# A change to a kernel

A Trainium2 kernel in raw Bass. Each change is traced through the code before it is run; then its result is given, and at the end why.

## The inputs

From the reference program:

~~~python
kernel_name = 'mk_gnn_preln_d2_gnn_r64_512ac5'
~~~

The reference program's inputs, by name, type and shape:

~~~text
x: float32 [100000, 128]
src: int32 [25000]
dst: int32 [25000]
edge_attr_128: float32 [25000, 128]
L0_gnn_msg_W1: float32 [384, 128]
L0_gnn_msg_b1: float32 [128]
L0_gnn_msg_W2: float32 [128, 128]
L0_gnn_msg_b2: float32 [128]
L0_gnn_upd_W1: float32 [256, 128]
L0_gnn_upd_b1: float32 [128]
L0_gnn_upd_W2: float32 [128, 128]
L0_gnn_upd_b2: float32 [128]
L0_gnn_ln_gamma: float32 [128]
L0_gnn_ln_beta: float32 [128]
L1_gnn_u: float32 [64, 128]
L1_gnn_W1a: float32 [256, 256]
L1_gnn_b1a: float32 [256]
L1_gnn_W1b: float32 [256, 128]
L1_gnn_b1b: float32 [128]
L1_gnn_W2a: float32 [384, 256]
L1_gnn_b2a: float32 [256]
L1_gnn_W2b: float32 [256, 128]
L1_gnn_b2b: float32 [128]
~~~

## The kernel

This version passes the check below. Parts that the changes do not touch are left out, as marked.

~~~python
from contextlib import ExitStack
import concourse.bass as bass
from concourse import mybir
F32 = mybir.dt.float32
BF16 = mybir.dt.bfloat16
I32 = mybir.dt.int32
ALU = mybir.AluOpType
ACT = mybir.ActivationFunctionType
P = 128
TILES = 4
GROUP = TILES * P
LN_EPS = 1e-5
NO_ROW = 1 << 20
class At:
    def __init__(self, turn, slot, per):
        self.turn, self.slot, self.per = turn, slot, per
    @staticmethod
    def number(i, per):
        return At(i // per, i % per, per)
    def __add__(self, lag):
        return At(self.turn + (self.slot + lag) // self.per, (self.slot + lag) % self.per, self.per)
    @property
    def index(self):
        return self.turn * self.per + self.slot
    @property
    def done(self):
        return self.turn * self.per + (self.slot + 1)
    def ring(self, n):
        return self.slot % n
    def uses(self, n, each=1):
        return self.turn * (self.per // n * each) + (self.slot // n + 1) * each
    def inside(self, groups):
        return not isinstance(self.turn, int) or 0 <= self.index < groups
    def quarter(self):
        return self.slot % 4, At(self.turn, self.slot // 4, self.per // 4)
def steps(eng, body, first, end, loop_turns, per):
    a, b = loop_turns
    if b > a:
        for i in range(first, a * per):
            body(At.number(i, per))
        with eng.Fori(a, b) as turn:
            for slot in range(per):
                body(At(turn, slot, per))
    for i in range(b * per if b > a else first, end):
        body(At.number(i, per))
def ring_landed(g, n, dmas=1):
    return g.uses(n, 16 * dmas)
def build(nc, x, edge_attr_T, src_cols, dst_cols, next_cols, dst_rows, prev_rows,
          bias_columns, bias_rows_f, free_rows, msg_W1, msg_W2, upd_W1, upd_W2, W1a, W1b, W2a, W2b, out):
    n_nodes, D = x.shape
    NG = -(-n_nodes // GROUP)
    EG = src_cols.shape[0]
    n_edges = EG * GROUP
    assert D == P and NG > 12 and EG >= 8
    x1_table = nc.dram_tensor("x1_scratch", [n_nodes + n_edges, D], F32, kind="Internal").ap()
    x1, x1_edge = x1_table[0:n_nodes, :], x1_table[n_nodes:n_nodes + n_edges, :]
    MAP_COLS = -(-n_nodes // P)
    row_map = nc.dram_tensor("row_map_scratch", [P * MAP_COLS, 1], I32, kind="Internal").ap()
    edge_row_d = nc.dram_tensor("edge_row_scratch", [EG, P, TILES], I32, kind="Internal").ap()
    src_row_d = nc.dram_tensor("src_row_scratch", [EG, P, TILES], I32, kind="Internal").ap()
    same_d = nc.dram_tensor("same_scratch", [EG, GROUP], F32, kind="Internal").ap()
    rcount_d = nc.dram_tensor("rcount_scratch", [EG, GROUP], F32, kind="Internal").ap()
    counts_d = nc.dram_tensor("counts_scratch", [2, EG, GROUP], BF16, kind="Internal").ap()
    rowidx_d = nc.dram_tensor("rowidx_scratch", [EG, P, TILES], I32, kind="Internal").ap()
    carry_d = nc.dram_tensor("carry_scratch", [3, EG + 1], F32, kind="Internal").ap()
    ctx = ExitStack()
    with ctx:
        def sb(name, shape, dt=F32):
            return ctx.enter_context(nc.sbuf_tensor(name, shape, dt))
        def sem(name):
            return ctx.enter_context(nc.semaphore(name))
        def sems(prefix, names):
            return {n: sem(f"{prefix}_{n}") for n in names.split()}
        def slot_sems(name, n):
            return [sem(f"{name}{k}") for k in range(n)]
# ... lines 76 to 113 left out
        def take(n):
            n_taken[0] += n
            return room[n_taken[0] - n:n_taken[0]]
# ... lines 117 to 126 left out
        a_mT, a_sum, a_uT = take(1), take(2), take(1)
        a_t, a_that, a_scaled, a_new, a_same = take(1), take(1), take(1), take(1), take(1)
        n_taken[0] = 0
        b_xs, b_xd, b_xb, b_new = take(4), take(4), take(4), take(4)
# ... lines 131 to 139 left out
        class Norms:
            def __init__(self, name):
                def two(what, *shape):
                    return [sb(f"{name}_{what}{k}", [P, 12, *shape]) for k in range(2)]
                self.stats = two("stats", 6)
                self.both, self.diff, self.sq = two("both"), two("diff"), two("sq")
                self.mean, self.sumsq, self.sd, self.rstd, self.shift = (
                    two("mean"), two("sumsq"), two("sd"), two("rstd"), two("shift"))
        node_norms, edge_norms = Norms("nn"), Norms("en")
        bank = [ctx.enter_context(nc.psum_tensor(f"bank{k}", big, F32)) for k in range(8)]
        hT_ps, v0_ps, v1_ps, o_ps, d_ps = bank[0:5]
# ... lines 151 to 154 left out
        L = sems("lists", "idx idx_out count ends_out ends_in carry carry_out carry_in rcount rcount_out")
        W = sems("folded", "pe dve rows_in")
        N = sems("n", "stats link var sd norms xn hT_ps hT u_ps uT d_ps t that scaled xb x1 "
                      "x1n h1T_ps h1T v0_ps v1_ps v0T v1T o_ps out")
        n_x_in, n_x1_stored, n_out_stored = slot_sems("n_x_in", 4), slot_sems("n_x1_stored", 8), slot_sems("n_out_stored", 2)
        A = sems("a", "stats t_stats link var sd norms xsn xdn s_ps d_ps sT dT m_ps mT sum u_ps uT o_ps xb t that scaled new")
# ... lines 161 to 166 left out
        B = sems("b", "stats link var sd norms xsn xdn s_ps d_ps sT dT m_ps mT z_ps zT sum agg u_ps uT o_ps xb new")
        b_src_in, b_scattered, b_outidx_in = (slot_sems(f"b_{w}", 4) for w in ("src_in", "scattered", "outidx_in"))
        b_idx_in, b_xd_in, b_attr_in, b_same_in = (slot_sems(f"b_{w}_in", n) for w, n in (("idx", 4), ("xd", 4), ("attr", 2), ("same", 2)))
        N_WEIGHT_DMAS = 9
        N_COL_DMAS = 2
        MAP_TURNS = -(-EG // 4)
        A_STEPS = (-8, max(NG + 9, 4 * (EG + 2), 8 * MAP_TURNS + 2 * (EG + 1)))
        A_LOOP = (2, min((NG - 4) // 8, (EG - 2) // 2))
        SET_STEPS, SET_LOOP = (0, 8 * MAP_TURNS), (2, min(A_LOOP[1], (EG - 1) // 4))
        GET_STEPS, GET_LOOP = (8 * MAP_TURNS, A_STEPS[1]), (MAP_TURNS + 1, min(A_LOOP[1], MAP_TURNS + (EG - 1) // 4))
        B_STEPS, B_LOOP = (-4, EG + 3), (1, (EG - 4) // 4)
        def all_landed(eng, slots, groups, dmas=1):
            for k, s in enumerate(slots):
                eng.wait_ge(s, 16 * dmas * len(range(k, groups, len(slots))))
        def first_phase_done(eng):
            eng.wait_ge(N["out"], NG)
            eng.wait_ge(A["new"], EG)
            all_landed(eng, n_x1_stored, NG)
            all_landed(eng, n_out_stored, NG)
            all_landed(eng, a_stored, EG)
        def wait_all(eng, pairs):
            for _, count_ in pairs:
                if not isinstance(count_, int):
                    eng.lower_val(count_)
            eng.wait_ge(ident_ready, 2)
            for semaphore, count_ in pairs:
                eng.wait_ge(semaphore, count_)
        NO_LOOP = (0, 0)
        def map_group(i):
            return At(i.turn, i.slot // 2, 4)
        def last_group(g):
            return isinstance(g.turn, int) and g.index == NG - 1
        def node_rows(t, g):
            rows = t[n_nodes - GROUP:n_nodes, :] if last_group(g) else t[bass.ds(g.index * GROUP, GROUP), :]
            return rows.rearrange("(p j) f -> p (j f)", p=P)
        def edge_rows(t, g):
            return t[bass.ds(g.index * GROUP, GROUP), :].rearrange("(j p) f -> p j f", p=P)
        def tiles(t):
            return t[:, :].rearrange("p (j f) -> p j f", j=TILES)
        def tile(t, j):
            return t[:, j * P:(j + 1) * P]
        def list_row(t, g):
            return t[bass.ds(g.index, 1), :].broadcast_to([P, GROUP])
        def idx_cols(t, g):
            return t[bass.ds(g.index, 1), :, :].rearrange("o p j -> (o p) j")
        block = ctx.enter_context(nc.Block())
        @block.sync
        def _(sp):
            def list_loads():
                sp.dma_start(cols[:, :], bias_columns).then_inc(bias_cols_in, 16)
                sp.dma_start(bias_f[:, :, :], bias_rows_f.rearrange("(o b) f -> o b f", o=1)).then_inc(bias_cols_in, 16)
                sp.dma_start(dstc[:, :, :], dst_cols.rearrange("g p j -> p g j")).then_inc(edge_lists_in, 16)
                sp.dma_start(nextc[:, :, :], next_cols.rearrange("g p j -> p g j")).then_inc(edge_lists_in, 16)
                sp.dma_start(dstr, dst_rows).then_inc(edge_lists_in, 16)
                sp.dma_start(prevr, prev_rows).then_inc(edge_lists_in, 16)
# ... lines 222 to 232 left out
                    sp.dma_start(edge_row_d.rearrange("g p j -> p g j"), edge_row[:, :, :]).then_inc(L["idx_out"], 16)
                    sp.wait_ge(L["idx_out"], 48)
                    sp.wait_ge(L["count"], 2)
                    sp.dma_start(carry_d[0:1, 0:EG].rearrange("o g -> g o"), count[:, GROUP - 1:GROUP]).then_inc(L["ends_out"], 16)
                    sp.dma_start(carry_d[1:2, 0:EG].rearrange("o g -> g o"), through[:, GROUP - 1:GROUP]).then_inc(L["ends_out"], 16)
                    sp.wait_ge(L["ends_out"], 32)
                    sp.dma_start(ends[:, 0, :], carry_d[0:1, 0:EG]).then_inc(L["ends_in"], 16)
                    sp.dma_start(ends[:, 1, :], carry_d[1:2, 0:EG]).then_inc(L["ends_in"], 16)
                if i == 2:
                    sp.wait_ge(L["carry"], 2)
                    sp.dma_start(carry_d[2:3, :], carries[:, :]).then_inc(L["carry_out"], 16)
                    sp.wait_ge(L["carry_out"], 16)
                    sp.dma_start(carry_in[:, :], carry_d[2:3, 0:EG].rearrange("o g -> g o")).then_inc(L["carry_in"], 16)
                    sp.wait_ge(W["dve"], 8)
                    for k in range(6):
                        sp.dma_start(msg_upd_rows[k:k + 1, :], msg_upd_parts[:, k % 3, :]).then_inc(W["rows_in"], 16)
                if i == 4:
                    sp.wait_ge(L["rcount"], 3)
                    sp.dma_start(counts_d[0], counts_hi).then_inc(L["idx_out"], 16)
                    sp.dma_start(counts_d[1], counts_lo).then_inc(L["idx_out"], 16)
                    sp.wait_ge(L["idx_out"], 80)
                if i == 6:
                    sp.wait_ge(L["rcount"], 5)
                    sp.dma_start(rcount_d, rcount).then_inc(L["rcount_out"], 16)
            def step(i):
                g = i + 3
                if g.inside(NG):
                    if (g + -4).inside(NG):
                        sp.wait_ge(N["xb"], (g + -4).done)
                        sp.wait_ge(N["xn"], (g + -4).done)
                    sp.dma_start(n_x[g.ring(4)][:, :], node_rows(x, g)).then_inc(n_x_in[g.ring(4)], 16)
                if isinstance(i.turn, int):
                    list_stores(i.index)
                q, e = i.quarter()
                f = e + 2
                if q == 0 and f.inside(EG):
                    r = f.ring(2)
                    if (f + -2).inside(EG):
                        sp.wait_ge(a_xs_in[r], ring_landed(f + -2, 2, TILES))
                        sp.wait_ge(a_xd_in[r], ring_landed(f + -2, 2, TILES))
                    sp.dma_start(srcidx[r][:, :], idx_cols(src_cols, f)).then_inc(a_idx_in[r], 16)
                    sp.dma_start(dstidx[r][:, :], idx_cols(dst_cols, f)).then_inc(a_idx_in[r], 16)
                f = e
                if q == 1 and f.inside(EG):
                    if (f + -1).inside(EG):
                        sp.wait_ge(A["sum"], (f + -1).done)
                    sp.dma_start(a_same[0][:, :], list_row(same_d, f)).then_inc(a_same_in[0], 16)
                f = e + -1
                if q == 0 and f.inside(EG):
                    if (f + -1).inside(EG):
                        wait_all(sp, [(A["u_ps"], (f + -1).done)])
                    for part in range(2):
                        sp.dma_start(a_counts[3 * part:3 * part + 3, :],
                                     counts_d[part][bass.ds(f.index, 1), :].broadcast_to([3, GROUP])).then_inc(a_counts_in, 16)
                f = e + -2
                if q == 2 and f.inside(EG):
                    sp.wait_ge(A["new"], f.done)
                    sp.dma_start(edge_rows(x1_edge, f), tiles(a_new[0])).then_inc(a_stored[0], 16)
                f = e + 1
                if q == 3 and f.inside(EG):
                    r = f.ring(2)
                    if (f + -2).inside(EG):
                        sp.wait_ge(A["m_ps"], (f + -2).done)
                    sp.dma_start(a_attrT[r][:, :], edge_attr_T[:, bass.ds(f.index * GROUP, GROUP)]).then_inc(a_attr_in[r], 16)
                g = i + -3
                if g.inside(NG):
                    sp.wait_ge(N["x1"], g.done)
                    if last_group(g):
                        p = g + -1
                        sp.wait_ge(n_x1_stored[p.ring(8)], ring_landed(p, 8))
                    sp.dma_start(node_rows(x1, g), n_x1[g.ring(8)][:, :]).then_inc(n_x1_stored[g.ring(8)], 16)
                g = i + -8
                if g.inside(NG):
                    sp.wait_ge(N["out"], g.done)
                    if last_group(g):
                        p = g + -1
                        sp.wait_ge(n_out_stored[p.ring(2)], ring_landed(p, 2))
                    sp.dma_start(node_rows(out, g), n_out[g.ring(2)][:, :]).then_inc(n_out_stored[g.ring(2)], 16)
            def map_set_loads(m):
                r = m.ring(2)
                if (m + -2).inside(EG):
                    wait_all(sp, [(map_set[r], ring_landed(m + -2, 2, TILES))])
                sp.dma_start(map_idx[r][:, :], idx_cols(rowidx_d, m)).then_inc(map_set_in[r], 16)
                sp.dma_start(map_rows[r][:, :], idx_cols(edge_row_d, m)).then_inc(map_set_in[r], 16)
            def map_set_step(i):
                step(i)
                m = map_group(i)
                if isinstance(m.turn, int) and m.index == 0 and i.slot == 0:
                    map_set_loads(m)
                if i.slot % 2 == 0 and (m + 1).inside(EG):
                    map_set_loads(m + 1)
            def map_get_step(i):
                step(i)
                m = map_group(i) + (1 - 4 * MAP_TURNS)
                if i.slot % 2 == 0 and m.inside(EG):
                    r = m.ring(2)
                    if (m + -2).inside(EG):
                        wait_all(sp, [(map_got[r], ring_landed(m + -2, 2, TILES))])
                    sp.dma_start(map_idx[r][:, :], idx_cols(src_cols, m)).then_inc(map_get_in[r], 16)
                m = map_group(i) + (-1 - 4 * MAP_TURNS)
                if i.slot % 2 == 0 and m.inside(EG):
                    r = m.ring(2)
                    wait_all(sp, [(map_got[r], ring_landed(m, 2, TILES))])
                    sp.dma_start(idx_cols(src_row_d, m), map_rows[r][:, :]).then_inc(map_stored[r], 16)
            steps(sp, step, A_STEPS[0], -2, NO_LOOP, 8)
            list_loads()
            steps(sp, step, -2, SET_STEPS[0], NO_LOOP, 8)
            steps(sp, map_set_step, *SET_STEPS, SET_LOOP, 8)
            all_landed(sp, map_set, EG, TILES)
            sp.dma_start(map_idx[0][:, :], idx_cols(src_cols, At.number(0, 4))).then_inc(map_get_in[0], 16)
            steps(sp, map_get_step, *GET_STEPS, GET_LOOP, 8)
# ... lines 344 to 380 left out
        def _(pe):
            def transpose4(ps, src):
                for j in range(TILES):
                    last = pe.transpose(tile(ps, j), tile(src, j), ident[:, :])
                return last
            def product(ps, weights, h, parts):
                for k, (row, part) in enumerate(parts):
                    last = pe.matmul(ps[:, :], weights[:, row, h * P:(h + 1) * P], part[:, :],
                                     start=(k == 0), stop=(k == len(parts) - 1))
                return last
            def rows_product(ps, bias, parts, weights):
                if bias is not None:
                    pe.matmul(ps[:, :], ones3[:, :], bias_rows[:, bias, :], start=True, stop=False)
                for j in range(TILES):
                    for h, part in enumerate(parts):
                        last_of = h == len(parts) - 1
                        last = pe.matmul(tile(ps, j), tile(part, j), weights[:, h, :], start=(bias is None and h == 0),
                                         stop=(last_of and (bias is None or j == TILES - 1)))
                return last
# ... lines 400 to 478 left out
            pe.wait_ge(b2a_ready, 1)
            steps(pe, step, 0, 1, NO_LOOP, 8)
            pe.wait_ge(W["dve"], 1)
            pe.matmul(bank[7][:, 2 * P:3 * P], msg_W2T[:, :], upd_W1s[:, 1, :], start=True, stop=True)
            pe.matmul(bank[7][0:1, 3 * P:4 * P], cols[:, MSG_B2:MSG_B2 + 1], upd_W1s[:, 1, :], start=True, stop=True
                      ).then_inc(W["pe"], 1)
            steps(pe, step, 1, A_STEPS[1], A_LOOP, 8)
            def edge_step(i):
                ta_ps, tb_ps, z_ps, d_ps = bank[0:4]
                m_ps, u_ps = bank[4:6], bank[6:8]
                g = i
                if g.inside(EG):
                    r = g.ring(2)
                    pe.wait_ge(B["sT"], g.done)
                    pe.wait_ge(b_attr_in[r], ring_landed(g, 2))
                    product(m_ps[0], W1as, 0, [(0, b_sT[r]), (1, b_attrT[r])])
                    product(m_ps[1], W1as, 1, [(0, b_sT[r]), (1, b_attrT[r])]).then_inc(B["m_ps"], 1)
                g = i + -1
                if g.inside(EG):
                    r = g.ring(2)
                    pe.wait_ge(B["dT"], g.done)
                    pe.wait_ge(B["agg"], g.done)
                    product(u_ps[0], W2as, 0, [(0, b_dT[r]), (1, b_agg[r])])
                    product(u_ps[1], W2as, 1, [(0, b_dT[r]), (1, b_agg[r])]).then_inc(B["u_ps"], 1)
                g = i
                if g.inside(EG):
                    r = g.ring(2)
                    pe.wait_ge(B["mT"], g.done)
                    product(z_ps, W1bs, 0, [(0, b_mT[0][r]), (1, b_mT[1][r])]).then_inc(B["z_ps"], 1)
                g = i + 1
                if g.inside(EG):
                    r = g.ring(2)
                    pe.wait_ge(B["xsn"], g.done)
                    transpose4(ta_ps, b_xsn[r]).then_inc(B["s_ps"], 1)
                    pe.wait_ge(B["xdn"], g.done)
                    transpose4(tb_ps, b_xdn[r]).then_inc(B["d_ps"], 1)
                g = i + -1
                if g.inside(EG):
                    r = g.ring(2)
                    if (g + -1).inside(EG):
                        pe.wait_ge(B["new"], (g + -1).done)
                    pe.wait_ge(B["uT"], g.done)
                    rows_product(d_ps, None, [b_uT[0][r], b_uT[1][r]], W2bs).then_inc(B["o_ps"], 1)
            first_phase_done(pe)
            steps(pe, edge_step, *B_STEPS, B_LOOP, 4)
        @block.scalar
        def _(act):
            def relu(out_, in_, bias=None):
                if bias is None:
                    return act.activation(out_[:, :], in_[:, :], ACT.Relu)
                return act.activation(out_[:, :], in_[:, :], ACT.Relu, bias=bias)
            def col(k):
                return cols[:, k:k + 1]
            def root(norms, r):
                return act.activation(norms.sd[r][:, :], norms.sumsq[r][:, :], ACT.Sqrt, bias=eps[:, :], scale=1.0 / D)
            def norm(norms, r, stream, dst, src):
                for j in range(TILES):
                    c = stream * TILES + j
                    last = act.activation(tile(dst, j), tile(src, j), ACT.Identity,
                                          bias=norms.shift[r][:, c:c + 1], scale=norms.rstd[r][:, c:c + 1])
                return last
            act.dma_start(free_b[:, :, :], free_rows.rearrange("(o k) f -> o k f", o=1).broadcast_to([P, 3, P])
                          ).then_inc(weights_in, 16)
            for dst, src in ((upd_W1s, upd_W1), (upd_W2s, upd_W2), (W2as, W2a), (W2bs, W2b),
                             (msg_W1s, msg_W1), (msg_W2s, msg_W2), (W1as, W1a), (W1bs, W1b)):
                act.dma_start(dst[:, :, :], src.rearrange("(k p) n -> p k n", p=P)).then_inc(weights_in, 16)
            act.wait_ge(const_ready, 5)
            def step(i):
                q, e = i.quarter()
                g = i + -6
                if g.inside(NG):
                    act.wait_ge(N["v0_ps"], g.done)
                    relu(n_v0T[g.ring(2)], v0_ps, b2a_full[:, 0:1]).then_inc(N["v0T"], 1)
                    act.wait_ge(N["v1_ps"], g.done)
                    relu(n_v1T[g.ring(2)], v1_ps, b2a_full[:, 1:2]).then_inc(N["v1T"], 1)
                f = e + -1
                if q == 1 and f.inside(EG):
                    act.wait_ge(A["u_ps"], f.done)
                    relu(a_uT[0], a_ps[2], col(UPD_B1)).then_inc(A["uT"], 1)
                g = i + -5
                if g.inside(NG):
                    act.wait_ge(N["h1T_ps"], g.done)
                    relu(n_h1T[g.ring(2)], hT_ps).then_inc(N["h1T"], 1)
                g = i
                if g.inside(NG):
                    act.wait_ge(N["u_ps"], g.done)
                    relu(n_uT[g.ring(2)], v0_ps, col(UPD_B1)).then_inc(N["uT"], 1)
                b = i + 1
                if b.inside(NG + 5):
                    act.wait_ge(N["norms"], b.done)
                g = i + -2
                if g.inside(NG):
                    if (g + -2).inside(NG):
                        act.wait_ge(N["scaled"], (g + -2).done)
                    norm(node_norms, b.ring(2), 1, n_that[g.ring(2)], n_t[g.ring(2)]).then_inc(N["that"], 1)
                g = i + -4
                if g.inside(NG):
                    if (g + -2).inside(NG):
                        act.wait_ge(N["h1T_ps"], (g + -2).done)
                    norm(node_norms, b.ring(2), 2, n_x1n[g.ring(2)], n_x1[g.ring(8)]).then_inc(N["x1n"], 1)
                b = i + 2
                if b.inside(NG + 5):
                    act.wait_ge(N["var"], b.done)
                    root(node_norms, b.ring(2)).then_inc(N["sd"], 1)
                g = i + 1
                if g.inside(NG):
                    act.wait_ge(N["hT_ps"], g.done)
                    relu(n_hT[g.ring(2)], hT_ps).then_inc(N["hT"], 1)
                f = e
                if q == 2 and f.inside(EG):
                    act.wait_ge(A["m_ps"], f.done)
                    if (f + -1).inside(EG):
                        act.wait_ge(A["sum"], (f + -1).done)
                    relu(a_mT[0], a_ps[0], col(MSG_B1)).then_inc(A["mT"], 1)
                f = e + -2
                if q == 0 and f.inside(EG):
                    act.wait_ge(A["norms"], e.done)
                    if (f + -1).inside(EG):
                        act.wait_ge(A["scaled"], (f + -1).done)
                    norm(edge_norms, e.ring(2), 2, a_that[0], a_t[0]).then_inc(A["that"], 1)
                b = e + 1
                if q == 3 and b.inside(EG + 2):
                    act.wait_ge(A["var"], b.done)
                    root(edge_norms, b.ring(2)).then_inc(A["sd"], 1)
                f = e
                if q == 1 and f.inside(EG):
                    act.wait_ge(A["s_ps"], f.done)
                    relu(a_sT[0], a_ps[0]).then_inc(A["sT"], 1)
                    act.wait_ge(A["d_ps"], f.done)
                    relu(a_dT[f.ring(2)], a_ps[1]).then_inc(A["dT"], 1)
            steps(act, step, A_STEPS[0], 0, NO_LOOP, 8)
            act.wait_ge(bias_cols_in, 16 * N_COL_DMAS)
            act.wait_ge(b2a_ready, 1)
            steps(act, step, 0, A_STEPS[1], A_LOOP, 8)
            def edge_step(i):
                ta_ps, tb_ps, z_ps, d_ps = bank[0:4]
                m_ps, u_ps = bank[4:6], bank[6:8]
                g = i
                if g.inside(EG):
                    r = g.ring(2)
                    act.wait_ge(B["m_ps"], g.done)
                    relu(b_mT[0][r], m_ps[0], col(B1A))
                    relu(b_mT[1][r], m_ps[1], col(B1A + 1)).then_inc(B["mT"], 1)
                g = i + -1
                if g.inside(EG):
                    r = g.ring(2)
                    act.wait_ge(B["u_ps"], g.done)
                    relu(b_uT[0][r], u_ps[0], b2a_full[:, 0:1])
                    relu(b_uT[1][r], u_ps[1], b2a_full[:, 1:2]).then_inc(B["uT"], 1)
                g = i
                if g.inside(EG):
                    r = g.ring(2)
                    act.wait_ge(B["z_ps"], g.done)
                    if (g + -2).inside(EG):
                        act.wait_ge(B["sum"], (g + -2).done)
                    act.activation(b_zT[r][:, :], z_ps[:, :], ACT.Identity, bias=col(B1B)).then_inc(B["zT"], 1)
                g = i + 2
                if g.inside(EG):
                    act.wait_ge(B["var"], g.done)
                    root(edge_norms, g.ring(2)).then_inc(B["sd"], 1)
                g = i + 1
                if g.inside(EG):
                    r = g.ring(2)
                    act.wait_ge(B["s_ps"], g.done)
                    relu(b_sT[r], ta_ps).then_inc(B["sT"], 1)
                    act.wait_ge(B["d_ps"], g.done)
                    relu(b_dT[r], tb_ps).then_inc(B["dT"], 1)
            first_phase_done(act)
            steps(act, edge_step, *B_STEPS, B_LOOP, 4)
        @block.vector
        def _(dve):
            def stats(norms, r, stream, src):
                for j in range(TILES):
                    last = dve.bn_stats(norms.stats[r][:, stream * TILES + j, :], tile(src, j))
                return last
            def variances(norms, r, link, n):
                s = norms.stats[r]
                dve.tensor_tensor(norms.diff[r][:, :], s[:, :, 1], s[:, :, 4], ALU.subtract).then_inc(link, 1)
                dve.tensor_tensor(norms.both[r][:, :], s[:, :, 2], s[:, :, 5], ALU.add)
                dve.wait_ge(link, 3 * n - 2)
                dve.scalar_tensor_tensor(out=norms.sq[r][:, :], in0=norms.diff[r][:, :], scalar=D / 4.0,
                                         in1=norms.diff[r][:, :], op0=ALU.mult, op1=ALU.mult).then_inc(link, 1)
                dve.scalar_tensor_tensor(out=norms.mean[r][:, :], in0=norms.diff[r][:, :], scalar=-0.5, in1=s[:, :, 1],
                                         op0=ALU.mult, op1=ALU.add)
                dve.wait_ge(link, 3 * n - 1)
                return dve.tensor_tensor(norms.sumsq[r][:, :], norms.sq[r][:, :], norms.both[r][:, :], ALU.add)
            def invert(norms, r, link, n):
                dve.reciprocal(norms.rstd[r][:, :], norms.sd[r][:, :]).then_inc(link, 1)
                dve.wait_ge(link, 3 * n)
                return dve.scalar_tensor_tensor(out=norms.shift[r][:, :], in0=norms.mean[r][:, :], scalar=-1.0,
                                                in1=norms.rstd[r][:, :], op0=ALU.mult, op1=ALU.mult)
            def norm(norms, r, stream, dst, src):
                for j in range(TILES):
                    c = stream * TILES + j
                    last = dve.tensor_scalar(tile(dst, j), tile(src, j), norms.mean[r][:, c:c + 1],
                                             norms.rstd[r][:, c:c + 1], ALU.subtract, ALU.mult)
                return last
            for norms in (node_norms, edge_norms):
                for r in range(2):
                    dve.memset(norms.stats[r][:, :, :], 0.0).then_inc(const_ready, 1)
# ... lines 679 to 712 left out
            def step(i):
# ... lines 714 to 719 left out
                if g.inside(NG):
                    norm(node_norms, b.ring(2), 0, n_xn[g.ring(4)], n_x[g.ring(4)]).then_inc(N["xn"], 1)
                if q == 0 and e.inside(EG + 2):
                    dve.wait_ge(A["sd"], e.done)
                    invert(edge_norms, e.ring(2), A["link"], e.done).then_inc(A["norms"], 1)
                if q == 1 and e.inside(EG):
                    if (e + -1).inside(EG):
                        dve.wait_ge(A["s_ps"], (e + -1).done)
                    norm(edge_norms, e.ring(2), 0, a_xsn[0], a_xs[e.ring(2)]).then_inc(A["xsn"], 1)
                    norm(edge_norms, e.ring(2), 1, a_xdn[e.ring(2)], a_xd[e.ring(2)]).then_inc(A["xdn"], 1)
                g = i + -7
                if g.inside(NG):
                    dve.wait_ge(N["o_ps"], g.done)
                    if (g + -2).inside(NG):
                        dve.wait_ge(n_out_stored[g.ring(2)], ring_landed(g + -2, 2))
                    dve.tensor_tensor(n_out[g.ring(2)][:, :], o_ps[:, :], n_x1[g.ring(8)][:, :], ALU.add
                                      ).then_inc(N["out"], 1)
                g = i + -1
                if g.inside(NG):
                    dve.wait_ge(N["d_ps"], g.done)
                    if (g + -2).inside(NG):
                        dve.wait_ge(N["that"], (g + -2).done)
                    dve.scalar_tensor_tensor(out=n_t[g.ring(2)][:, :], in0=n_xn[g.ring(4)][:, :], scalar=0.0,
                                             in1=d_ps[:, :], op0=ALU.max, op1=ALU.add).then_inc(N["t"], 1)
                f = e + -1
                if q == 0 and f.inside(EG):
                    dve.wait_ge(a_same_in[0], ring_landed(f, 1))
                    dve.wait_ge(A["mT"], f.done)
                    before = 0.0
                    if (f + -1).inside(EG):
                        dve.wait_ge(A["sum"], (f + -1).done)
                        before = a_sum[(f + -1).ring(2)][:, GROUP - 1:GROUP]
                    dve.tensor_tensor_scan(a_sum[f.ring(2)][:, :], a_same[0][:, :], a_mT[0][:, :], before,
                                           ALU.mult, ALU.add).then_inc(A["sum"], 1)
                b = i + 2
                r = b.ring(2)
                g, last = b, None
                if g.inside(NG):
                    dve.wait_ge(n_x_in[g.ring(4)], ring_landed(g, 4))
                    last = stats(node_norms, r, 0, n_x[g.ring(4)])
                g = i + -3
                if g.inside(NG):
                    dve.wait_ge(N["x1"], g.done)
                    last = stats(node_norms, r, 2, n_x1[g.ring(8)])
                g = i + -1
                if g.inside(NG):
                    dve.wait_ge(N["t"], g.done)
                    last = stats(node_norms, r, 1, n_t[g.ring(2)])
                if b.inside(NG + 5):
                    last.then_inc(N["stats"], 1)
                    dve.wait_ge(N["stats"], b.done)
                    variances(node_norms, r, N["link"], b.done).then_inc(N["var"], 1)
                eb = e + 1
                if q == 2 and eb.inside(EG):
                    dve.wait_ge(a_xs_in[eb.ring(2)], ring_landed(eb, 2, TILES))
                    stats(edge_norms, eb.ring(2), 0, a_xs[eb.ring(2)])
                    dve.wait_ge(a_xd_in[eb.ring(2)], ring_landed(eb, 2, TILES))
                    stats(edge_norms, eb.ring(2), 1, a_xd[eb.ring(2)]).then_inc(A["stats"], 1)
                f = e + -1
                if q == 3 and f.inside(EG):
                    dve.wait_ge(A["o_ps"], f.done)
                    dve.scalar_tensor_tensor(out=a_t[0][:, :], in0=a_xdn[f.ring(2)][:, :], scalar=0.0,
                                             in1=a_ps[2][:, :], op0=ALU.max, op1=ALU.add).then_inc(A["t"], 1)
                if q == 3 and eb.inside(EG + 2):
                    if f.inside(EG):
                        dve.wait_ge(A["t"], f.done)
                        stats(edge_norms, eb.ring(2), 2, a_t[0]).then_inc(A["t_stats"], 1)
                        dve.wait_ge(A["t_stats"], f.done)
                    if eb.inside(EG):
                        dve.wait_ge(A["stats"], eb.done)
                    variances(edge_norms, eb.ring(2), A["link"], eb.done).then_inc(A["var"], 1)
                g = i
                if g.inside(NG):
                    if (g + -4).inside(NG):
                        dve.wait_ge(N["x1"], (g + -4).done)
                    dve.tensor_tensor(tiles(n_xb[g.ring(4)]), tiles(n_x[g.ring(4)]), beta_b.unsqueeze(1).broadcast_to([P, TILES, P]),
                                      ALU.add).then_inc(N["xb"], 1)
                if isinstance(i.turn, int):
                    edge_counts(i.index)
            steps(dve, step, A_STEPS[0], -2, NO_LOOP, 8)
            dve.wait_ge(bias_cols_in, 16 * N_COL_DMAS)
            def wide(k):
                return bias_parts[:, k, :, :].rearrange("o b (j f) -> o b j f", j=TILES)
            rests = [bias_f[:, :, :], bias_rest[:, 0, :, :], bias_rest[:, 1, :, :]]
            n = 0
            for k in range(3):
                for b in range(2):
                    dve.tensor_copy(wide(k)[:, b, :, :],
                                    rests[k][:, b, :].unsqueeze(1).broadcast_to([1, TILES, P])).then_inc(bias_chain, 1)
                n += 2
                dve.wait_ge(bias_chain, n)
                if k < 2:
                    dve.tensor_tensor(rests[k + 1], rests[k], wide(k)[:, :, 0, :], ALU.subtract).then_inc(bias_chain, 1)
                    n += 1
                    dve.wait_ge(bias_chain, n)
            steps(dve, step, -2, 0, NO_LOOP, 8)
            dve.wait_ge(W["pe"], 1)
            dve.tensor_tensor(b2a_full[:, :], bank[7][:, 0:2], cols[:, B2A:B2A + 2], ALU.add).then_inc(b2a_ready, 1)
            dve.wait_ge(edge_lists_in, 64)
            dve.tensor_tensor(samec[:, :, :], dstc[:, :, :], nextc[:, :, :], ALU.is_equal).then_inc(L["idx"], 1)
            dve.wait_ge(L["idx"], 1)
            dve.scalar_tensor_tensor(out=rowidx[:, :, :], in0=samec[:, :, :], scalar=float(NO_ROW), in1=dstc[:, :, :],
                                     op0=ALU.mult, op1=ALU.add).then_inc(L["idx"], 1)
            dve.tensor_tensor(samer, dstr, prevr, ALU.is_equal).then_inc(L["idx"], 1)
            dve.wait_ge(L["idx"], 3)
            dve.tensor_tensor_scan(count, samer, ones_r, 0.0, ALU.mult, ALU.add).then_inc(L["count"], 1)
            dve.tensor_tensor_scan(through, samer, zeros_r, 1.0, ALU.mult, ALU.add).then_inc(L["count"], 1)
            dve.tensor_copy(msg_W2T[:, :], bank[7][:, P:2 * P]).then_inc(W["dve"], 1)
            dve.wait_ge(weights_in, 16 * N_WEIGHT_DMAS)
            steps(dve, step, 0, A_STEPS[1], A_LOOP, 8)
            def edge_step(i):
                d_ps = bank[3]
                g = i + -1
                if g.inside(EG):
                    r = g.ring(2)
                    dve.wait_ge(b_same_in[r], ring_landed(g, 2, 2))
                    dve.wait_ge(B["zT"], g.done)
# ... lines 837 to 845 left out
                if g.inside(EG):
                    dve.wait_ge(B["sd"], g.done)
                    r = g.ring(2)
                    invert(edge_norms, r, B["link"], g.done).then_inc(B["norms"], 1)
                    norm(edge_norms, r, 0, b_xsn[r], b_xs[g.ring(4)]).then_inc(B["xsn"], 1)
                    norm(edge_norms, r, 1, b_xdn[r], b_xd[g.ring(4)]).then_inc(B["xdn"], 1)
                g = i + 2
                if g.inside(EG):
                    r = g.ring(2)
                    dve.wait_ge(b_src_in[g.ring(4)], ring_landed(g, 4, TILES))
                    stats(edge_norms, r, 0, b_xs[g.ring(4)])
                    dve.wait_ge(b_xd_in[g.ring(4)], ring_landed(g, 4))
                    stats(edge_norms, r, 1, b_xd[g.ring(4)]).then_inc(B["stats"], 1)
                    dve.wait_ge(B["stats"], g.done)
                    variances(edge_norms, r, B["link"], g.done).then_inc(B["var"], 1)
                g = i + -2
                if g.inside(EG):
# ... lines 863 to 871 left out
        def _(pool):
            pool.memset(ident[:, :], 0.0).then_inc(ident_ready, 1)
            pool.wait_ge(ident_ready, 1)
            pool.affine_select(out=ident[:, :], in_=ident[:, :], compare_op=ALU.not_equal, fill=1.0, base=0,
                               pattern=[[-1, P]], channel_multiplier=1).then_inc(ident_ready, 1)
            pool.iota(own_row[:, :], pattern=[[1, MAP_COLS]], base=0, channel_multiplier=MAP_COLS).then_inc(ident_ready, 1)
            pool.iota(edge_row[:, :, :], pattern=[[GROUP, EG], [P, TILES]], base=n_nodes, channel_multiplier=1
                      ).then_inc(ident_ready, 1)
            def over_tiles(dst, src, row, op):
                return pool.tensor_tensor(tiles(dst), tiles(src), row.unsqueeze(1).broadcast_to([P, TILES, P]), op)
            def gather(dst, table, idx, j, semaphore):
                pool.indirect_dma_start(out=tile(dst, j), out_offset=None, in_=table,
                                        in_offset=bass.IndirectOffsetOnAxis(ap=idx[:, j:j + 1], axis=0)
                                        ).then_inc(semaphore, 16)
            def scatter(table, idx, src, semaphore):
                for j in range(TILES):
                    pool.indirect_dma_start(out=table, in_=tile(src, j), in_offset=None,
                                            out_offset=bass.IndirectOffsetOnAxis(ap=idx[:, j:j + 1], axis=0),
                                            bounds_check=n_nodes - 1, oob_is_err=False).then_inc(semaphore, 16)
            def step(i):
                q, e = i.quarter()
                g = i + -2
                if g.inside(NG):
                    s = g.ring(2)
                    pool.wait_ge(N["that"], g.done)
                    over_tiles(n_scaled[s], n_that[s], gamma_b, ALU.mult).then_inc(N["scaled"], 1)
                    pool.wait_ge(N["scaled"], g.done)
                    if (g + -8).inside(NG):
                        pool.wait_ge(N["out"], (g + -8).done)
                        pool.wait_ge(n_x1_stored[g.ring(8)], ring_landed(g + -8, 8))
                    pool.wait_ge(N["xb"], g.done)
                    pool.tensor_tensor(n_x1[g.ring(8)][:, :], n_scaled[s][:, :], n_xb[g.ring(4)][:, :], ALU.add
                                       ).then_inc(N["x1"], 1)
                f = e + 2 if q else e + 1
                r = f.ring(2)
                if f.inside(EG):
                    first = q in (1, 3)
                    if first:
                        waits = [(a_idx_in[r], ring_landed(f, 2, 2))]
                        if (f + -2).inside(EG):
                            waits.append((A["xsn" if q == 1 else "xdn"], (f + -2).done))
                            if q == 3:
                                waits.append((A["xb"], (f + -2).done))
                        wait_all(pool, waits)
                    for j in ((0, 1) if first else (2, 3)):
                        if q in (1, 2):
                            gather(a_xs[r], x, srcidx[r], j, a_xs_in[r])
                        else:
                            gather(a_xd[r], x, dstidx[r], j, a_xd_in[r])
                if q == 2 and e.inside(EG):
                    pool.wait_ge(a_xd_in[e.ring(2)], ring_landed(e, 2, TILES))
                    if (e + -2).inside(EG):
                        pool.wait_ge(A["new"], (e + -2).done)
                    over_tiles(a_xb[e.ring(2)], a_xd[e.ring(2)], beta_b, ALU.add).then_inc(A["xb"], 1)
                f = e + -2
                if q == 1 and f.inside(EG):
                    pool.wait_ge(A["that"], f.done)
                    if (f + -1).inside(EG):
                        pool.wait_ge(A["new"], (f + -1).done)
                    over_tiles(a_scaled[0], a_that[0], gamma_b, ALU.mult).then_inc(A["scaled"], 1)
                    pool.wait_ge(A["scaled"], f.done)
                    if (f + -1).inside(EG):
                        pool.wait_ge(a_stored[0], ring_landed(f + -1, 1))
                    pool.tensor_tensor(a_new[0][:, :], a_scaled[0][:, :], a_xb[f.ring(2)][:, :], ALU.add
                                       ).then_inc(A["new"], 1)
            def map_set_step(i):
                m = map_group(i)
                r, half = m.ring(2), i.slot % 2
                if m.inside(EG):
                    if half == 0:
                        wait_all(pool, [(map_set_in[r], ring_landed(m, 2, 2))])
                    for j in (2 * half, 2 * half + 1):
                        pool.indirect_dma_start(out=row_map, in_=map_rows[r][:, j:j + 1], in_offset=None,
                                                out_offset=bass.IndirectOffsetOnAxis(ap=map_idx[r][:, j:j + 1], axis=0),
                                                bounds_check=n_nodes - 1, oob_is_err=False).then_inc(map_set[r], 16)
                step(i)
            def map_get_step(i):
                m = map_group(i) + -4 * MAP_TURNS
                r, half = m.ring(2), i.slot % 2
                if m.inside(EG):
                    if half == 0:
                        waits = [(map_get_in[r], ring_landed(m, 2))]
                        if (m + -2).inside(EG):
                            waits.append((map_stored[r], ring_landed(m + -2, 2)))
                        wait_all(pool, waits)
                    for j in (2 * half, 2 * half + 1):
                        pool.indirect_dma_start(out=map_rows[r][:, j:j + 1], out_offset=None, in_=row_map,
                                                in_offset=bass.IndirectOffsetOnAxis(ap=map_idx[r][:, j:j + 1], axis=0)
                                                ).then_inc(map_got[r], 16)
                step(i)
            steps(pool, step, A_STEPS[0], 0, NO_LOOP, 8)
            pool.wait_ge(weights_in, 16 * N_WEIGHT_DMAS)
            pool.wait_ge(map_own_in, 16)
            steps(pool, map_set_step, *SET_STEPS, SET_LOOP, 8)
            all_landed(pool, map_set, EG, TILES)
            steps(pool, map_get_step, *GET_STEPS, GET_LOOP, 8)
            first_phase_done(pool)
            def edge_step(i):
                g = i + 3
                if g.inside(EG):
                    r = g.ring(4)
                    waits = [(b_idx_in[r], ring_landed(g, 4))]
                    if (g + -4).inside(EG):
                        waits.append((B["xsn"], (g + -4).done))
                    wait_all(pool, waits)
                    for j in range(TILES):
                        gather(b_xs[r], x1_table, srcidx[r], j, b_src_in[r])
                g = i + 1
                if g.inside(EG):
                    r = g.ring(4)
                    pool.wait_ge(b_xd_in[r], ring_landed(g, 4))
# ... lines 983 to 991 left out
def kernel(**inputs):
# ... lines 993 to 995 left out
    a = {k: np.ascontiguousarray(v) for k, v in inputs.items()}
    n_edges = a["src"].shape[0]
    groups = -(-n_edges // GROUP)
    pad = groups * GROUP - n_edges
    def padded(v, fill):
        return np.concatenate([v, np.full((pad,) + v.shape[1:], fill, v.dtype)])
    def columns(v):
        return np.ascontiguousarray(v.reshape(groups, TILES, P).transpose(0, 2, 1))
    dst, none = a["dst"], np.full(1, -1, a["dst"].dtype)
    arrays = {
        "x": a["x"],
        "edge_attr_T": np.ascontiguousarray(padded(a["edge_attr_128"], 0).T),
        "src_cols": columns(padded(a["src"], 0)),
        "dst_cols": columns(padded(dst, 0)),
        "next_cols": columns(padded(np.concatenate([dst[1:], none]), 0)),
        "dst_rows": padded(dst, -1).reshape(groups, GROUP),
        "prev_rows": padded(np.concatenate([none, dst[:-1]]), -2).reshape(groups, GROUP),
    }
    columns_of = [a["L0_gnn_msg_b1"], a["L0_gnn_msg_b2"], a["L0_gnn_upd_b1"], a["L1_gnn_b1a"], a["L1_gnn_b1b"],
# ... lines 1015 to 1023 left out
    aps = {k: nc.dram_tensor(k, v.shape, mybir.dt.from_np(v.dtype), kind="ExternalInput").ap() for k, v in arrays.items()}
    out = nc.dram_tensor("out", a["x"].shape, F32, kind="ExternalOutput").ap()
# ... lines 1026 to 1029 left out
~~~

## The check

Each version is built for the chip and then run in the instruction-level simulator with its race detector on. The run must end, and the outputs must be finite and agree with the reference within bounds. A version can fail by a data race, a semaphore race, a deadlock, NaN or inf, wrong values, a read of memory that it has not written, or a refusal by the build. The simulator fills memory that was never written with NaN and refuses most reads of bytes that still belong to an earlier tile. The race detector takes semaphore waits and drains, with what follows from them, as order. Queue order serves between TensorE's matmuls and transposes, except in the row-tile case below; on another engine it does not order a compute instruction's write after an earlier compute instruction's read, whatever the distance. It also counts as data races, when nothing orders them, two engines on one PSUM bank and 32-partition quadrant, reads included; two matmuls from different row tiles of one tiling mode into one bank and quadrant; and two Pool instructions in which different Q7 cores both read or both write the same 16 partitions, the cores being counted from each operand's start partition. A wait on an engine's compute instruction covers its earlier compute instructions. Most reads of SBUF or PSUM bytes last written under another tensor's name are refused, padding included.

## Change 1, to the kernel above

~~~diff
--- before.py
+++ after.py
@@ -285,7 +285,7 @@
                         sp.dma_start(a_counts[3 * part:3 * part + 3, :],
                                      counts_d[part][bass.ds(f.index, 1), :].broadcast_to([3, GROUP])).then_inc(a_counts_in, 16)
                 f = e + -2
-                if q == 2 and f.inside(EG):
+                if q == 3 and f.inside(EG):
                     sp.wait_ge(A["new"], f.done)
                     sp.dma_start(edge_rows(x1_edge, f), tiles(a_new[0])).then_inc(a_stored[0], 16)
                 f = e + 1
@@ -531,8 +531,8 @@
                 return cols[:, k:k + 1]
             def root(norms, r):
                 return act.activation(norms.sd[r][:, :], norms.sumsq[r][:, :], ACT.Sqrt, bias=eps[:, :], scale=1.0 / D)
-            def norm(norms, r, stream, dst, src):
-                for j in range(TILES):
+            def norm(norms, r, stream, dst, src, which=range(TILES)):
+                for j in which:
                     c = stream * TILES + j
                     last = act.activation(tile(dst, j), tile(src, j), ACT.Identity,
                                           bias=norms.shift[r][:, c:c + 1], scale=norms.rstd[r][:, c:c + 1])
@@ -595,7 +595,9 @@
                     act.wait_ge(A["norms"], e.done)
                     if (f + -1).inside(EG):
                         act.wait_ge(A["scaled"], (f + -1).done)
-                    norm(edge_norms, e.ring(2), 2, a_that[0], a_t[0]).then_inc(A["that"], 1)
+                    norm(edge_norms, e.ring(2), 2, a_that[0], a_t[0], (0, 1))
+                if q == 1 and f.inside(EG):
+                    norm(edge_norms, e.ring(2), 2, a_that[0], a_t[0], (2, 3)).then_inc(A["that"], 1)
                 b = e + 1
                 if q == 3 and b.inside(EG + 2):
                     act.wait_ge(A["var"], b.done)
@@ -924,7 +926,7 @@
                         pool.wait_ge(A["new"], (e + -2).done)
                     over_tiles(a_xb[e.ring(2)], a_xd[e.ring(2)], beta_b, ALU.add).then_inc(A["xb"], 1)
                 f = e + -2
-                if q == 1 and f.inside(EG):
+                if q == 2 and f.inside(EG):
                     pool.wait_ge(A["that"], f.done)
                     if (f + -1).inside(EG):
                         pool.wait_ge(A["new"], (f + -1).done)
~~~

### Trace

1. The hunks, in order.
 - SP: the store of `a_new[0]` into `x1_edge` (wait `A["new"]`, increment `a_stored[0]`) moves from q == 2 to q == 3.
 - ACT `norm` gains `which`, a range of tile indices, default all four.
 - ACT step: the stream-2 norm from `a_t[0]` into `a_that[0]` is split, tiles 0, 1 at q == 0 and tiles 2, 3 at q == 1; `A["that"]` is now raised by the second half.
 - Pool step: the block that writes `a_scaled[0]` and `a_new[0]` (raising `A["scaled"]` and `A["new"]`) moves from q == 1 to q == 2.

2. Indices. `quarter` gives q = slot % 4 and e = At(turn, slot // 4, 2). For i = 8, 9, 10, 11 (turn 1, slots 0 to 3) e.index is 2 and q is 0 to 3. With f = e − 2 the first active group is f = 0, at e = 2. The loop starts at turn 2, so these steps are unrolled.

3. `norm` with `which`: for (2, 3) and stream 2, c is 10 and 11, inside the 12 columns. `last` is bound in both halves. Other callers keep the default and are unaffected.

4. Does the second ACT half use valid statistics? `shift` and `rstd` of slot e.ring(2) are written by `invert` at q == 0 of e, and the q == 0 half waits `A["norms"]` at e.done. They are rewritten at e + 2, after `A["sd"]` of e + 2, which ACT raises at q == 3 of e + 1, behind this half. The wait covers earlier ACT instructions, so that rewrite is ordered.

5. Is `a_that[0]` overwritten too early? The q == 0 half waits `A["scaled"]` for f − 1 and the q == 1 half follows on the same engine. Pool reads after `A["that"]`, now raised by the later half. One increment per group remains, so the counts hold.

6. Is `a_t[0]` overwritten under the second half? DVE writes group e − 1 at q == 3 after `A["o_ps"]`. Its producer chain runs through `A["uT"]`, and `relu(a_uT[0], ...)` at q == 1 is issued before the second half, so that chain no longer covers tiles 2, 3. While nodes run, DVE in the same step earlier waits `N["that"]` for i − 3, which ACT raises in step i − 1, the q == 2 step, behind the second half. At i = 11 this is group 8, raised in ACT step 10, and NG > 12 keeps it active. Once nodes are exhausted the order would rest on PE lines that are left out, so that tail stays open.

7. The Pool move. In the Pool step at q == 2 the printed order is, first:
 `if q == 2 and e.inside(EG):` … `if (e + -2).inside(EG): pool.wait_ge(A["new"], (e + -2).done)` and then `over_tiles(a_xb[...])`.
 After it comes `f = e + -2`, `if q == 2 and f.inside(EG):`, with `A["new"]` raised at its end by the add into `a_new[0]`.
 Can the first wait be met? At e = 0 and e = 1, e − 2 is negative, so no wait is emitted. At i = 10, e = 2, the wait is `A["new"]` ≥ (0).done = 1. The only printed increment for phase A is the Pool add in the moved block, for group 0, which sits later in this same step. At q == 1 (i = 9) nothing raises it any more. `A["new"]` is therefore 0 when Pool reaches the wait.

8. Could another engine raise it, or Pool pass it? SP only waits on `A["new"]` in its printed lines, ACT's printed step never raises it, and the Pool step is printed whole. In the old placement, new(0) was issued at i = 9, one step before the wait at i = 10. Now Pool waits on an instruction behind it in its own stream, and the Trainium skill on the architecture gives each engine its own instruction stream and program counter, so the sequencer cannot go round the wait. EG ≥ 8 makes e = 2 and group 0 exist in every case.

9. What follows elsewhere: SP at i = 11 waits `A["new"]` ≥ 1 for its store and stops there; Pool's `N["x1"]` stops after group 8, so DVE and ACT run dry a few steps later. The moved SP store alone would have been consistent: `a_stored[0]` for f − 1 is issued at q == 3 of e − 1, ahead of Pool's wait on it at q == 2 of e.

10. Weighing. The Pool self-wait at i = 10 is certain on every schedule. The `a_t` tail is only possible and lies much later; at i = 11 it is covered. The forecast is a run that stops with Pool waiting for `A["new"]` to reach 1.

Verdict before the run: it deadlocks (chance of passing: 2 in 100).

### Result

The version deadlocked.

~~~text
DeadlockException: Deadlock detected!
simulate(): machine quiescent with 11 timeline(s) still parked — deadlock:
  Core 0: PL waits for an instruction of its own.
  The program has branches, so an instruction said to be still to come may never run.
  Core 0: PL is stuck at I-8148 (TensorTensor, kernel.py:883): a_new (Sem182) is 0 and must be >= 1. PL I-8152 (TensorTensor, kernel.py:937) would add 1, but comes 2 instructions after this wait, on the same engine; 14 more instructions would add to it.
  Core 0: DVE is stuck at I-5821 (TensorTensor, kernel.py:737): n_out_stored1 (Sem159) is 16 and must be >= 32. SP I-213 (DMACopy, kernel.py:310) would add 16, but comes 3 instructions after I-207, where SP is stuck; 28 more instructions would add to it.
  Core 0: ACT is stuck at I-4130 (Activation, kernel.py:533): n_var (Sem123) is 14 and must be >= 15. DVE I-5851 (TensorTensor, kernel.py:666) would add 1, but comes 21 instructions after I-5821, where DVE is stuck; 26 more instructions would add to it.
  Core 0: PE is stuck at I-2093 (
~~~

## Trying a fix

Step 7 found it: `a_new` 0, wanted 1, is its `A["new"]` wait before the `a_xb` write; I-8152 is the moved add, two instructions later on Pool. The add must come before that wait. Reordering the blocks at q == 2 does this and keeps the later slot.

~~~diff
--- before.py
+++ after.py
@@ -921,9 +921,4 @@
                         else:
                             gather(a_xd[r], x, dstidx[r], j, a_xd_in[r])
-                if q == 2 and e.inside(EG):
-                    pool.wait_ge(a_xd_in[e.ring(2)], ring_landed(e, 2, TILES))
-                    if (e + -2).inside(EG):
-                        pool.wait_ge(A["new"], (e + -2).done)
-                    over_tiles(a_xb[e.ring(2)], a_xd[e.ring(2)], beta_b, ALU.add).then_inc(A["xb"], 1)
                 f = e + -2
                 if q == 2 and f.inside(EG):
@@ -937,4 +932,9 @@
                     pool.tensor_tensor(a_new[0][:, :], a_scaled[0][:, :], a_xb[f.ring(2)][:, :], ALU.add
                                        ).then_inc(A["new"], 1)
+                if q == 2 and e.inside(EG):
+                    pool.wait_ge(a_xd_in[e.ring(2)], ring_landed(e, 2, TILES))
+                    if (e + -2).inside(EG):
+                        pool.wait_ge(A["new"], (e + -2).done)
+                    over_tiles(a_xb[e.ring(2)], a_xd[e.ring(2)], beta_b, ALU.add).then_inc(A["xb"], 1)
             def map_set_step(i):
                 m = map_group(i)
~~~

Group e − 2 is now added before Pool waits for it, and only then is its `a_xb` slot rewritten. `A["xb"]` is still raised before the q == 3 gathers wait on it, and no count changes. The remaining risk is the end of the node stream, where the order between ACT's second half and DVE's rewrite of `a_t[0]` rests partly on left-out lines; the node chain likely reaches far enough. Chance of passing: 87 in 100.

The patched version passed the check.

The run confirms the reordering, not tried on a chip: the deadlock is gone, both ACT halves and the later SP and Pool slots stay, and no wait is added. It gives up the slot that lay, before the change, between issuing the add and the `a_xb` wait on it. The simulated run showed no race on `a_t[0]`; the forecast's "the node chain likely reaches far enough" was a guess at left-out lines, and a pass does not show which wait orders that rewrite.

## Why change 1 failed

The rule comes from the code and the message: an engine must not wait for an increment that lies behind the wait in its own stream.

In the passing kernel the block that raises `A["new"]` ran at q == 1, one slot before the `a_xb` wait on the same group at q == 2. Sharing a slot, only the order of the two blocks decides.

A chip would hang as well: the Trainium skill (PSUM) calls the GpSimdE queue strict FIFO, and the architecture page gives each engine its own instruction stream.

The trace in hindsight. The forecast was right; step 7 decided it. A clause of step 9 is false.

Step 9: "Pool's `N["x1"]` stops after group 8, so DVE and ACT run dry". Group 8 is right, but DVE parks at i = 12 on n_out_stored1, 16 where 32 is needed, ahead of its `N["x1"]` wait in that step. Output group 3's store is held because SP is stuck at I-207, likely the `a_new[0]` store. ACT then lacks n_var 15, behind DVE.

Step 8 could not see the omitted SP, PE and DVE lines; the message's a_new of 0 settles that doubt. Step 6's `a_t[0]` tail could not be judged from the failing run, which stopped before it.

To carry over. When a block that raises a semaphore moves to a later slot of a software pipeline, check that engine's own waits on that semaphore from the block's old place to its new one, and confirm that each wait still comes after the increments of its own stream that its count needs.
